# A change to a kernel

A Trainium2 kernel in raw Bass. Each change is traced through the code before it is run; then its result is given, and at the end why.

## The inputs

From the reference program:

~~~python
kernel_name = 'mk_conv_preact_d2_conv_nhwc256_80073b'
_drawn_inputs = setup_inputs
def setup_inputs(seed: int = 0):
    np.random.seed(seed)
    _w = jnp.asarray
    def _rec_inputs():
        import jax
        import jax.numpy as jnp
        _gk = jax.random.key(seed)
        x = -0.000125 + 0.9999 * jax.random.normal(jax.random.fold_in(_gk, 1), (8, 128, 128, 256), jnp.float32)
        return x
    x = _rec_inputs()
    def _L0_conv_setup():
        import jax, jax.numpy as jnp
        import numpy as np
        B, H, W, C = (8, 128, 128, 256)
        key = jax.random.key(seed)
        k1, k2 = jax.random.split(key)
        x = jax.random.normal(k1, (B, H, W, C), dtype=jnp.float32)
        gamma = jax.random.normal(k2, (), dtype=jnp.float32)
        return {'x': x, 'gamma': gamma}
    _L0_conv_all = _L0_conv_setup()
    _L0_conv_in = {k: v for k, v in _L0_conv_all.items() if k in ('gamma', )}
    del _L0_conv_all
    def _L1_conv_setup():
        import jax, jax.numpy as jnp
        import numpy as np
        B, H, W, C = (32, 64, 64, 256)
        CROP = 48
        ITER_N = 5
        def _conv2d_same(y, w, b):
            out = jax.lax.conv_general_dilated(y, w, window_strides=(1, 1), padding='SAME', dimension_numbers=('NHWC', 'HWIO', 'NHWC'))
            return out + b
        key = jax.random.key(seed)
        k0, k1, k2 = jax.random.split(key, 3)
        x = jax.random.normal(k0, (B, H, W, C), dtype=jnp.float32)
        w1 = jax.random.normal(k1, (3, 3, C, C), dtype=jnp.float32) * 0.02
        b1 = jnp.zeros((C,), dtype=jnp.float32)
        w2 = jax.random.normal(k2, (3, 3, C, C), dtype=jnp.float32) * 0.02
        b2 = jnp.zeros((C,), dtype=jnp.float32)
        return {'x': x, 'w1': w1, 'b1': b1, 'w2': w2, 'b2': b2}
    _L1_conv_all = _L1_conv_setup()
    _L1_conv_in = {k: v for k, v in _L1_conv_all.items() if k in ('w1', 'b1', 'w2', 'b2', )}
    del _L1_conv_all
    return {
        "x": x,
        "L0_conv_gamma": _L0_conv_in["gamma"],
        "L1_conv_w1": _L1_conv_in["w1"],
        "L1_conv_b1": _L1_conv_in["b1"],
        "L1_conv_w2": _L1_conv_in["w2"],
        "L1_conv_b2": _L1_conv_in["b2"],
    }
def setup_inputs(seed=0):
    import zlib
    import numpy as np
    out = dict(_drawn_inputs(seed))
    spreads = {'L1_conv_b1': (0.0, 0.8), 'L1_conv_b2': (0.0, 0.3)}
    factors = {'L1_conv_w1': 200.0, 'L1_conv_w2': 8.0}
    for name, (base, spread) in spreads.items():
        noise = np.random.default_rng([zlib.crc32(name.encode()), seed]).standard_normal(out[name].shape)
        drawn = base * np.exp(spread * noise) if base else spread * noise
        out[name] = jnp.asarray(drawn.astype(out[name].dtype))
    for name, factor in factors.items():
        out[name] = (out[name] * factor).astype(out[name].dtype)
    return out
~~~

## The kernel

This version passes the check below. Parts that the changes do not touch are left out, as marked.

~~~python
import concourse.bass as bass
from concourse import mybir
from contextlib import ExitStack
f32 = mybir.dt.float32
f16 = mybir.dt.float16
ALU = mybir.AluOpType
ACT = mybir.ActivationFunctionType
AX = mybir.AxisListType
B, H, W_, C = 8, 128, 128, 256
N = H * W_
P = 128
KB = C // P
GN = C // 32
CROP = 48
CR0 = (H - CROP) // 2
M = CROP * CROP
NJ = M // C
NS_ITER = 5
EPS = 1e-5
CT = 8
CHUNKS = N // (P * CT)
AG = 4
XA = 4
CYC_A = CHUNKS // XA
GPC = XA * CT // AG
AG_PER_CHUNK = CT // AG
HL = 4
H_AHEAD, L_AHEAD = HL - 1, HL - 2
POOL_ALONE, POOL_BESIDE = (0, 1, 3, 4, 6), (0, 1, 2, 3, 4, 5, 6, 7)
DVE_ALONE, DVE_BESIDE = (tuple(q for q in range(GPC) if q not in pool) for pool in (POOL_ALONE, POOL_BESIDE))
XC = 4
CG = CT // 2
FIRST_LOADS = (3, 5, 7, 9)
CROP_LOADS = (11, 13)
GRAN = CHUNKS * CG
GCYC = XC * CG
TB = 2
HT = 4
OB = 2
AHEAD = 2
CW = 2 * CROP
CTILES = M // CW
UPX = 3 * CW
UNITS = M // UPX
UROWS = UPX // NJ
CROPMM = [(jj, m) for jj in range((NJ + 1) // 2) for m in range(KB)]
FIRST = [("gram", 0), ("sums", 2), ("assemble", 1), ("mirror", 1)] + [("crop", 1)] * UNITS + [
    ("means", 1), ("stats", 2), ("rows", 1), ("outer", 1), ("scores", 1), ("maxima", 1), ("exp", 1), ("softmax", 1), ("scale", 1),
    ("matrix", 1), ("split", 1), ("weights", 3), ("squares", 3), ("stats1", 3)] + [("crop_product", 1)] * len(CROPMM) + [
    ("cov", 2)]
FIRST[0] = ("gram", GRAN - sum(c for _, c in FIRST))
SECOND = [("cov_assemble", 1), ("cov_mirror", 1), ("trace", 2), ("normal", 1)] + [("zy", 1), ("tyz", 1)] * (NS_ITER - 2) + [
    ("zv", 2), ("w1", 1), ("alpha", 2), ("gate", 0)]
NAMES = [name for name, _ in FIRST + SECOND]
STEADY = [(c, 0) for _, c in FIRST] + [(0, a) for _, a in SECOND]
A_IN_STEADY = sum(a for _, a in STEADY)
assert A_IN_STEADY % GPC == 0, A_IN_STEADY
A_AT = {"crop": 4, "means": 1, "rows": 1, "maxima": 1, "softmax": 1, "weights": 2, "squares": 1, "stats1": 1,
        "crop_product": 4, "cov": 1, "cov_assemble": 1, "cov_mirror": 1, "trace": 1, "normal": 1,
        "zy": 3, "tyz": 3, "zv": 2, "w1": 1, "alpha": 1, "gate": 1}
def spread(totals):
    plan = []
    for i, name in enumerate(NAMES):
        n, seen, total = NAMES.count(name), NAMES[:i].count(name), totals.get(name, 0)
        plan.append(total * (seen + 1) // n - total * seen // n)
    return plan
OPENING = [(0, a) for a in spread(A_AT)]
assert sum(a for _, a in OPENING) == CYC_A * GPC
LAST = [1] * (len(SECOND) - 1) + [0]
CLOSING = [(c - sum(LAST) * (name == "gram"), 0) for name, c in FIRST] + [(c, 0) for c in LAST]
assert all(min(counts) >= 0 for counts in STEADY + CLOSING)
DVE_LINKS = 45
A_CYCLES_BESIDE = A_IN_STEADY // GPC
def adds_before(b, alone, beside):
    steady = A_CYCLES_BESIDE * beside + (CYC_A - A_CYCLES_BESIDE) * alone + 1
    first_two = CYC_A * (alone + beside) + 2
    if isinstance(b, int) and b < 2:
        return b * (CYC_A * alone + 1)
    return b * steady + (first_two - 2 * steady)
def adds_in_cycle(b, i, alone, beside):
    before = adds_before(b, alone, beside) + i * alone
    return before if isinstance(b, int) and b == 0 else before + A_CYCLES_BESIDE * (beside - alone)
def gsums_before(i, j=0):
    n = sum(1 if jj == 0 else min(2, NJ - 2 * jj) for jj, _ in CROPMM[:i])
    return n + j
def filling(plan, c_step, a_step, a_ahead=0):
    at = [0, 0, 0]
    def a_run(g):
        if g + a_ahead < CYC_A * GPC:
            a_step(g + a_ahead)
    def fill(stage):
        assert NAMES[at[0]] == stage, (NAMES[at[0]], stage)
        for kind, step in ((0, c_step), (1, a_run)):
            for _ in range(plan[at[0]][kind]):
                step(at[1 + kind])
                at[1 + kind] += 1
        at[0] += 1
        if at[2] == 0 and at[0] + 1 < len(plan) and plan[at[0] + 1][1] and not any(a for _, a in plan[:at[0] + 1]):
            for first in range(a_ahead):
                a_step(first)
    return fill
def build(nc, x, gamma, w1, b1, w2, b2, out):
    x_chunks = x.rearrange("b h w c -> (b h w) c").rearrange("(n p t) c -> n p (t c)", p=P, t=CT)
    out_chunks = out.rearrange("b h w c -> (b h w) c").rearrange("(n p t) c -> n p (t c)", p=P, t=CT)
    x_crop = x[:, CR0:CR0 + CROP, CR0:CR0 + CROP, :].rearrange("b (t r) w c -> b r w t c", r=2)
    tap = [w[1, 1, :, :].rearrange("(k p) n -> p k n", p=P) for w in (w1, w2)]
    ctx = ExitStack()
    with ctx:
        def sb(name, shape, dt=f32):
            return ctx.enter_context(nc.sbuf_tensor(name, shape, dt))
        def sem(name):
            return ctx.enter_context(nc.semaphore(name))
        xa = sb("xa", [P, XA, CT * C])
        hl = sb("hl", [P, HL, AG, 2 * C], f16)
        accp = sb("accp", [P, AG * C])
        accd = sb("accd", [P, AG * C])
        xc = sb("xc", [P, XC, CT * C])
        hT = sb("hT", [P, HT, 2, 2, P], f16)
        lT = sb("lT", [P, HT, 2, 2, P], f16)
        ob = sb("ob", [P, OB, CT * C])
        wf = sb("wf", [P, KB, 2, C], f16)
        beta = sb("beta", [P, C])
        gsum = sb("gsum", [P, KB, C])
        xcr = sb("xcr", [CW, CTILES, C])
        xcT = sb("xcT", [P, KB, 2, M], f16)
        ghl = sb("ghl", [P, KB, NJ, 2, C], f16)
        g32 = sb("g32", [P, 2, 2 * C])
        Sx = sb("Sx", [P, KB, C + 2])
        S, rhs2 = Sx[:, :, 0:C], Sx[:, :, C:C + 2]
        Cm = sb("Cm", [P, KB, C])
        V = sb("V", [P, KB, C])
        Wm = sb("Wm", [P, KB, C])
        wsp = sb("wsp", [P, KB, 2, C], f16)
        prod = sb("prod", [P, KB, C])
        e0 = prod[:, :, :].rearrange("p k c -> p (k c)")
        YZ = sb("YZ", [P, KB, 2, C])
        e1 = YZ[:, 0, :, :].rearrange("p a c -> p (a c)")[:, 0:3 * P]
        Tm = V
        dg = g32[:, :, :].rearrange("p a (n c) -> p (a n) c", c=P)[:, 0:3 * KB, :].rearrange("p (n k) c -> p n k c", k=KB)
        ident = sb("ident", [P, P])
        i15 = sb("i15", [P, KB, C])
        onesf = sb("onesf", [P, P])
        zero16 = sb("zero16", [P, 2 * C], f16)
# ... lines 144 to 179 left out
        def bank(name):
            return ctx.enter_context(nc.psum_tensor(name, [P, 512], f32))
        P0, P1, MA, MB = bank("P0"), bank("P1"), bank("MA"), bank("MB")
        TP = [bank(f"TP{i}") for i in range(TB)]
        OP = [bank(f"OP{i}") for i in range(TB)]
        def cov_banks(a_of, c_of):
            return (P0, P1) if c_of is not None else (TP[0], TP[1])
        const_in = sem("const_in")
        const_ok = sem("const_ok")
# ... lines 189 to 205 left out
        e = {n: sem("e_" + n) for n in (
            "gram e0 e1 tdone s01 mirror acc sbc st gst ve r dg rows means expo den wsp_h wsp wdone wT_ps wT proj "
            "st1 gst1 ve1 r1 nb1 cov e0c e1c tdonec s01c mirrorc td sc trps tr sq z0 y0ps y0 "
            "v1 zvps y0c w1ps z2 ez ab dg2 rows2 wfh wf crop_free").split()}
        block = ctx.enter_context(nc.Block())
        @block.sync
        def _(sp):
            def load_a(n4, g, first=False):
                if not first:
                    free = sp.snap(n4 * 2 + 2 * (g + 1))
                    sp.wait_ge(l_done, free)
                    sp.wait_ge(xa_free_pool, free)
                sp.dma_start(xa[:, g % XA, :], x_chunks[n4 + g]).then_inc(xa_in[g % XA], 16)
            def load_cycles(b, lo, hi):
                with sp.Fori(lo, hi) as i:
                    n4 = sp.snap(b * CHUNKS + i * XA)
                    for s in range(XA):
                        load_a(n4, s)
            def load_crop(b, r):
                if not isinstance(b, int) or b > 0:
                    sp.wait_ge(e["crop_free"], b)
                sp.dma_start(xcr[r * CROP:(r + 1) * CROP, :, :], x_crop[b, r]).then_inc(crop_in, 16)
            def load_c(b, c):
                sp.wait_ge(t_done, b * GRAN + (c + 1) * CG)
                sp.dma_start(xc[:, c % XC, :], x_chunks[b * CHUNKS + c]).then_inc(xc_in[c % XC], 16)
            def store(b, c):
                complete = sp.snap(b * (GRAN // 2) + ((c + 1) * CG // 2 + 1))
                sp.wait_ge(even_done, complete)
                sp.wait_ge(odd_done, complete)
                sp.dma_start(out_chunks[b * CHUNKS + c], ob[:, c % OB, :]).then_inc(stored[c % OB], 16)
# ... lines 236 to 244 left out
            load_a(0, 3, first=True)
            load_cycles(0, 1, CYC_A)
            for r in range(2):
                load_crop(0, r)
            load_cycles(1, 0, 1)
            for r in range(2):
                load_crop(1, r)
            load_cycles(1, 1, CYC_A)
            for c in range(XC):
                load_c(0, c)
            with sp.Fori(1, B - 1) as b:
# ... lines 256 to 265 left out
                for s in range(XA):
                    load_a(ba * CHUNKS + 2 * XA, s)
                    load_c(b, s)
                load_cycles(ba, 3, CYC_A)
            for b in (B - 2, B - 1):
                for c in range(CHUNKS):
# ... lines 272 to 279 left out
        def _(pool):
# ... lines 281 to 296 left out
            pool.sem_inc(odd_done, 1)
            def add_group(before, b64, g, sums):
                cyc, q = divmod(g, GPC)
                if q not in sums:
                    return
                k, s = sums.index(q), q // 2
                done = cyc * len(sums) + k + 1
                pool.wait_ge(xa_in[s], b64 + 16 * (cyc + 1))
                pool.wait_ge(accp_done, before + done)
                grp_x = xa[:, s, (q % 2) * AG * C:(q % 2 + 1) * AG * C]
                nc.gpsimd.tensor_tensor(accp[:, :], accp[:, :], grp_x, ALU.add).then_inc(accp_done, 1)
                if k + 1 == len(sums) or sums[k + 1] // 2 != s:
                    pool.wait_ge(accp_done, before + (done + 1))
                    pool.sem_inc(xa_free_pool, AG_PER_CHUNK)
            def cycles(b, lo, hi):
                with pool.Fori(lo, hi) as i:
                    before = pool.snap(adds_in_cycle(b, i, len(POOL_ALONE), len(POOL_BESIDE)))
                    b64 = pool.snap(b * (CYC_A * 16) + i * 16)
                    for q in range(GPC):
                        add_group(before, b64, q, POOL_ALONE)
            def add_beta(h0, g):
                if g % 2 == 0:
                    return
                c, i = divmod(g, CG)
                pool.wait_ge(copied, h0 + (g // 2 + 2))
                dst = ob[:, c % OB, 2 * i * C:(2 * i + 2) * C].rearrange("p (t c) -> p t c", t=2)
                nc.gpsimd.tensor_tensor(dst, dst, beta[:, :].rearrange("p (a c) -> p a c", a=1).broadcast_to([P, 2, C]),
                                        ALU.add).then_inc(odd_done, 1)
            def pass_c(b):
                pool.wait_ge(e["ab"], b + 1)
                with pool.Fori(0, GRAN // GCYC) as i:
                    h0 = pool.snap(b * (GRAN // 2) + i * (GCYC // 2))
                    for g in range(GCYC):
                        add_beta(h0, g)
            def middle(b, n1, plan, c_of=None, a_of=None):
                if c_of is not None:
                    pool.wait_ge(e["ab"], b)
                    h0 = pool.snap(c_of * (GRAN // 2))
                bcm = pool.snap(b * len(CROPMM))
                if a_of is not None:
                    before = pool.snap(adds_before(a_of, len(POOL_ALONE), len(POOL_BESIDE)))
                    b64 = pool.snap(a_of * (CYC_A * 16))
                fill = filling(plan, lambda g: add_beta(h0, g), lambda g: add_group(before, b64, g, POOL_BESIDE))
                for stage in ["gram", "sums", "assemble", "mirror"] + ["crop"] * UNITS:
                    fill(stage)
                pool.wait_ge(e["ve"], n1)
                nc.gpsimd.tensor_tensor(cc[:, 0, :], ve[:, :], nhalf[:, :], ALU.pow).then_inc(e["r"], 1)
                for stage in NAMES[NAMES.index("means"):NAMES.index("squares")]:
                    fill(stage)
                pool.wait_ge(e["ve1"], n1)
                nc.gpsimd.tensor_tensor(r1[:, :], ve[:, :], nhalf[:, :], ALU.pow).then_inc(e["r1"], 1)
                fill("squares")
                fill("stats1")
                for i, (jj, m) in enumerate(CROPMM):
                    pool.wait_ge(g32_done, bcm + (i + 1))
                    gs = gsum[:, m, :]
                    for j in range(min(2, NJ - 2 * jj)):
                        src = g32[:, i % 2, j * C:(j + 1) * C]
                        if jj == 0 and j == 0:
                            nc.gpsimd.tensor_tensor(gs, src, g32[:, i % 2, C:2 * C], ALU.add).then_inc(gs_done, 1)
                        elif jj:
                            pool.wait_ge(gs_done, b * (2 * (NJ - 1)) + gsums_before(i, j))
                            nc.gpsimd.tensor_tensor(gs, gs, src, ALU.add).then_inc(gs_done, 1)
                    fill("crop_product")
                fill("cov")
                fill("cov_assemble")
                fill("cov_mirror")
                pool.wait_ge(e["tr"], n1)
                nc.gpsimd.tensor_tensor(sq[:, :], tr[:, :], half[:, :], ALU.pow).then_inc(e["sq"], 1)
                for stage in NAMES[NAMES.index("trace"):]:
                    fill(stage)
            cycles(0, 0, CYC_A)
            middle(0, 1, OPENING, a_of=1)
            with pool.Fori(1, B - 1) as b:
                ba = pool.snap(b + 1)
                middle(b, ba, STEADY, c_of=pool.snap(b - 1), a_of=ba)
                cycles(ba, A_CYCLES_BESIDE, CYC_A)
            middle(B - 1, B, CLOSING, c_of=B - 2)
            pass_c(B - 1)
        @block.scalar
        def _(act):
            act.sem_inc(gh_done, 2)
            act.sem_inc(copied, 1)
            def split_group(b32, b64, g):
                cyc, q = divmod(g, GPC)
                s = q // 2
                act.wait_ge(xa_in[s], b64 + 16 * (cyc + 1))
                act.wait_ge(hl_free, b32 + (g + 1))
                src = xa[:, s, (q % 2) * AG * C:(q % 2 + 1) * AG * C].rearrange("p (t c) -> p t c", t=AG)
                nc.scalar.activation(hl[:, q % HL, :, 0:C], src, ACT.Copy).then_inc(h_done, 1)
            def cycles(b, lo, hi, ahead):
                def cycle(i, end):
                    b32 = act.snap(b * (CYC_A * GPC) + i * GPC)
                    b64 = act.snap(b * (CYC_A * 16) + i * 16)
                    for q in range(ahead, end):
                        split_group(b32, b64, q)
                with act.Fori(lo, hi - 1) as i:
                    cycle(i, GPC + ahead)
                cycle(hi - 1, GPC)
            def split_t(g0, g):
                act.wait_ge(t_done, g0 + (g + 1 + GCYC))
                act.wait_ge(o_done, g0 + (g + 1))
                nc.scalar.activation(hT[:, g % HT].rearrange("p k t c -> p (k t c)"), TP[g % TB][:, :],
                                     ACT.Copy).then_inc(hT_done, 1)
            def evacuate(g0, s16, g):
                if g % 2 == 0:
                    return
                c, i = divmod(g, CG)
                if i == 1:
                    act.wait_ge(stored[c % OB], s16 + 16 * (c // OB + 1))
                act.wait_ge(o_done, g0 + (g + 1 + HT))
                nc.scalar.activation(ob[:, c % OB, 2 * i * C:(2 * i + 2) * C], OP[g % TB][:, :],
                                     ACT.Copy).then_inc(copied, 1)
            def pass_c(b):
# ... lines 411 to 421 left out
                for g in range(GCYC):
                    if g + AHEAD < GCYC:
                        split_t(g0, g + AHEAD)
                    evacuate(g0, s16, g)
            def middle(b, n1, plan, c_of=None, a_of=None):
                b16 = act.snap(b * 2 * UNITS)
                bcm = act.snap(b * len(CROPMM))
                bns = act.snap(b * (NS_ITER - 2))
                if a_of is not None:
                    b32 = act.snap(a_of * (CYC_A * GPC))
                    b64 = act.snap(a_of * (CYC_A * 16))
                if c_of is not None:
                    g0 = act.snap(c_of * GRAN)
                    s16 = act.snap(c_of * (CHUNKS // OB * 16))
                    for g in range(AHEAD):
                        split_t(g0, g)
                def c_step(g):
                    if g + AHEAD < GRAN:
                        split_t(g0, g + AHEAD)
                    evacuate(g0, s16, g)
                filler = filling(plan, c_step, lambda g: split_group(b32, b64, g), H_AHEAD)
                act.wait_ge(e["gram"], n1)
                if c_of is not None:
                    act.wait_ge(e["ab"], b)
                nc.scalar.activation(e0[:, :], P0[:, :], ACT.Copy).then_inc(e["e0"], 1)
                filler("gram")
                filler("sums")
                filler("assemble")
                act.wait_ge(e["mirror"], n1)
                nc.scalar.activation(S[:, 1, 0:P], MB[:, 384:512], ACT.Copy).then_inc(e["s01"], 1)
                filler("mirror")
                for u in range(UNITS):
                    for k in range(KB):
                        act.wait_ge(crop_t, b16 + (2 * u + k + 1))
                        nc.scalar.activation(
                            xcT[:, k, 0, :].rearrange("p (j c) -> p j c", j=NJ)[:, :, u * UROWS:(u + 1) * UROWS],
                            (MA, MB)[k][:, 0:UPX].rearrange("p (c j) -> p j c", j=NJ), ACT.Copy).then_inc(crop_h, 1)
                    filler("crop")
                for stage in ("means", "stats", "rows", "outer", "scores", "maxima"):
                    filler(stage)
                act.wait_ge(e["expo"], n1)
# ... lines 463 to 465 left out
                last.then_inc(e["den"], 1)
                for stage in ("exp", "softmax", "scale", "matrix"):
                    filler(stage)
                act.wait_ge(e["wdone"], n1)
                nc.scalar.activation(wsp[:, :, 0, :], Wm[:, :, :], ACT.Copy).then_inc(e["wsp_h"], 1)
                filler("split")
                act.wait_ge(e["wT_ps"], n1)
                nc.scalar.activation(prod[:, :, :].rearrange("p k c -> p (k c)"), cov_banks(a_of, c_of)[1][:, :],
                                     ACT.Copy).then_inc(e["wT"], 1)
                filler("weights")
                filler("squares")
                filler("stats1")
                act.wait_ge(e["nb1"], n1)
                for i, (jj, m) in enumerate(CROPMM):
                    n = min(2, NJ - 2 * jj) * C
                    act.wait_ge(cm_done, bcm + (i + 1))
                    act.wait_ge(ghl_done, bcm + (i + 1))
                    if i >= 2:
                        act.wait_ge(gs_done, b * (2 * (NJ - 1)) + gsums_before(i - 1))
                    nc.scalar.activation(g32[:, i % 2, 0:n], (MA, MB)[m][:, 0:n], ACT.Identity,
                                         bias=nb1[:, m:m + 1], scale=r1[:, m:m + 1]).then_inc(g32_done, 1)
                    nc.scalar.activation(ghl[:, m, 2 * jj:2 * jj + n // C, 0, :],
                                         (MA, MB)[m][:, 0:n].rearrange("p (j c) -> p j c", c=C), ACT.Identity,
                                         bias=nb1[:, m:m + 1], scale=r1[:, m:m + 1]).then_inc(gh_done, 1)
                    filler("crop_product")
                act.wait_ge(e["cov"], n1)
                nc.scalar.activation(e0[:, :], cov_banks(a_of, c_of)[0][:, :], ACT.Copy).then_inc(e["e0c"], 1)
                filler("cov")
                filler("cov_assemble")
                act.wait_ge(e["mirrorc"], n1)
                nc.scalar.activation(S[:, 1, 0:P], MB[:, 384:512], ACT.Copy).then_inc(e["s01c"], 1)
                filler("cov_mirror")
                filler("trace")
                act.wait_ge(e["y0ps"], n1)
                nc.scalar.activation(YZ[:, :, 0, :], MA[:, :].rearrange("p (k c) -> p k c", k=KB),
                                     ACT.Copy).then_inc(e["y0"], 1)
                filler("normal")
                for i in range(NS_ITER - 2):
                    filler("zy")
                    act.wait_ge(tyz_done, bns + (i + 1))
                    nc.scalar.activation(YZ[:, 0].rearrange("p a c -> p (a c)"), MA[:, :], ACT.Copy).then_inc(yz_act, 1)
                    filler("tyz")
                filler("zv")
                act.wait_ge(e["z2"], n1)
                nc.scalar.activation(ez[:, :], z2[:, :], ACT.Exp, scale=-1.0).then_inc(e["ez"], 1)
                filler("w1")
                filler("alpha")
                act.wait_ge(e["wfh"], n1)
                act.wait_ge(o_done, b * GRAN + HT)
                nc.scalar.activation(wf[:, :, 0, :], prod[:, :, :], ACT.Copy).then_inc(e["wf"], 1)
                filler("gate")
            cycles(0, 0, CYC_A, 0)
            act.wait_ge(w2_ps, 1)
            nc.scalar.activation(gam[:, :], MA[:, 0:1], ACT.Copy).then_inc(w2_ok, 1)
            nc.scalar.activation(w2r[:, :, :].rearrange("p k c -> p (k c)"), MB[:, :], ACT.Copy).then_inc(w2_ok, 1)
            middle(0, 1, OPENING, a_of=1)
            with act.Fori(1, B - 1) as b:
                ba = act.snap(b + 1)
                middle(b, ba, STEADY, c_of=act.snap(b - 1), a_of=ba)
                cycles(ba, A_CYCLES_BESIDE, CYC_A, H_AHEAD)
            middle(B - 1, B, CLOSING, c_of=B - 2)
            pass_c(B - 1)
        @block.vector
        def _(dve):
# ... lines 530 to 543 left out
            def clear_sums():
                nc.vector.memset(accp[:, :], 0.0).then_inc(accp_done, 1)
                nc.vector.memset(accd[:, :], 0.0).then_inc(accd_done, 1)
            def split_group(b32, b64, before, g, sums):
                cyc, q = divmod(g, GPC)
                s = q // 2
                done = cyc * len(sums) + sum(z < q for z in sums) + 1
                grp_x = xa[:, s, (q % 2) * AG * C:(q % 2 + 1) * AG * C]
                if q in sums:
                    dve.wait_ge(xa_in[s], b64 + 16 * (cyc + 1))
                    dve.wait_ge(accd_done, before + done)
                    nc.vector.tensor_tensor(accd[:, :], accd[:, :], grp_x, ALU.add).then_inc(accd_done, 1)
                dve.wait_ge(h_done, b32 + (g + 1))
                nc.vector.tensor_tensor(hl[:, q % HL, :, C:2 * C], grp_x.rearrange("p (t c) -> p t c", t=AG),
                                        hl[:, q % HL, :, 0:C], ALU.subtract).then_inc(l_done, 1)
            def cycles(b, lo, hi, ahead):
                def cycle(i, end):
                    b32 = dve.snap(b * (CYC_A * GPC) + i * GPC)
                    b64 = dve.snap(b * (CYC_A * 16) + i * 16)
                    before = dve.snap(adds_in_cycle(b, i, len(DVE_ALONE), len(DVE_BESIDE)))
                    for q in range(ahead, end):
                        split_group(b32, b64, before, q, DVE_ALONE)
                with dve.Fori(lo, hi - 1) as i:
                    cycle(i, GPC + ahead)
                cycle(hi - 1, GPC)
            def split_t(g0, g):
                dve.wait_ge(hT_done, g0 + (g + 1))
                sub = nc.vector.tensor_tensor(lT[:, g % HT].rearrange("p k t c -> p (k t c)"), TP[g % TB][:, :],
                                              hT[:, g % HT].rearrange("p k t c -> p (k t c)"), ALU.subtract)
                sub.then_inc(lT_done, 1)
            def evacuate(g0, s16, g):
                if g % 2:
                    return
                c, i = divmod(g, CG)
                if i == 0:
                    dve.wait_ge(stored[c % OB], s16 + 16 * (c // OB + 1))
                dve.wait_ge(o_done, g0 + (g + 1 + HT))
                dst = ob[:, c % OB, 2 * i * C:(2 * i + 2) * C].rearrange("p (t c) -> p t c", t=2)
                nc.vector.tensor_tensor(dst, OP[g % TB][:, :].rearrange("p (t c) -> p t c", t=2),
                                        beta[:, :].rearrange("p (a c) -> p a c", a=1).broadcast_to([P, 2, C]),
                                        ALU.add).then_inc(even_done, 1)
            def pass_c(b):
# ... lines 586 to 597 left out
                for g in range(GCYC):
                    if g + AHEAD < GCYC:
                        split_t(g0, g + AHEAD)
                    evacuate(g0, s16, g)
            def middle(b, n1, plan, c_of=None, a_of=None):
                if a_of is not None:
                    b32 = dve.snap(a_of * (CYC_A * GPC))
                    b64 = dve.snap(a_of * (CYC_A * 16))
                    before = dve.snap(adds_before(a_of, len(DVE_ALONE), len(DVE_BESIDE)))
                    before_alone = dve.snap(adds_in_cycle(a_of, 0, len(DVE_ALONE), len(DVE_BESIDE)))
                if c_of is not None:
                    dve.wait_ge(e["ab"], b)
                    g0 = dve.snap(c_of * GRAN)
# ... lines 611 to 613 left out
                def c_step(g):
                    if g + AHEAD < GRAN:
                        split_t(g0, g + AHEAD)
                    evacuate(g0, s16, g)
                def a_step(g):
                    if g < sum(a for _, a in plan):
                        split_group(b32, b64, before, g, DVE_BESIDE)
                    else:
                        split_group(b32, b64, before_alone, g, DVE_ALONE)
                filler = filling(plan, c_step, a_step, L_AHEAD)
                b16 = dve.snap(b * 2 * UNITS)
                bcm = dve.snap(b * len(CROPMM))
                bns = dve.snap(b * (NS_ITER - 2))
                b0 = dve.snap(b * DVE_LINKS)
                links = [0]
                def link(ins):
                    links[0] += 1
                    ins.then_inc(dve_link, 1)
                    dve.wait_ge(dve_link, b0 + links[0])
                tt, ts, stt = nc.vector.tensor_tensor, nc.vector.tensor_scalar, nc.vector.scalar_tensor_tensor
                cp = nc.vector.tensor_copy
                def diag(dst, ps, junk=0):
                    for k in range(KB):
                        last = nc.vector.tensor_tensor_reduce(out=Tm[:, k, junk:junk + P], in0=ps[k], in1=ident[:, :], scale=1.0,
                                                              scalar=0.0, op0=ALU.mult, op1=ALU.add,
                                                              accum_out=dst[:, k:k + 1])
                    return last
                def row_products(dst, row, matrix, junk):
                    return nc.vector.tensor_tensor_reduce(out=junk, in0=row, in1=matrix, scale=1.0, scalar=0.0,
                                                          op0=ALU.mult, op1=ALU.add, accum_out=dst)
                def stationary(cols):
                    return tt(dg[:, 2], onesf[:, :].rearrange("p (a c) -> p a c", a=1).broadcast_to([P, KB, P]),
                              cols.rearrange("p (n a) -> p n a", a=1).broadcast_to([P, KB, P]), ALU.mult)
                def diagonals(cols, n):
                    return tt(dg[:, 0:n].rearrange("p n k c -> p (n k) c"),
                              ident[:, :].rearrange("p (a c) -> p a c", a=1).broadcast_to([P, n * KB, P]),
                              cols.rearrange("p (n a) -> p n a", a=1).broadcast_to([P, n * KB, P]), ALU.mult)
                def assemble(e0n, tn, dn):
                    dve.wait_ge(e[e0n], n1)
                    tt(S[:, 0, :], e0[:, 0:C], e0[:, C:2 * C], ALU.add)
                    link(tt(S[:, 1, P:C], e1[:, 0:P], e1[:, 2 * P:3 * P], ALU.add))
                    dve.wait_ge(e[tn], n1)
                    tt(S[:, 0, :], S[:, 0, :], MB[:, 0:C], ALU.add)
                    tt(S[:, 1, P:C], S[:, 1, P:C], MB[:, C:3 * P], ALU.add).then_inc(e[dn], 1)
                dve.wait_ge(e["gram"], n1)
                cp(e1[:, :], P1[:, 0:3 * P]).then_inc(e["e1"], 1)
                dve.wait_ge(accp_done, adds_before(n1, len(POOL_ALONE), len(POOL_BESIDE)))
                dve.wait_ge(accd_done, adds_before(n1, len(DVE_ALONE), len(DVE_BESIDE)))
                link(tt(accd[:, :], accd[:, :], accp[:, :], ALU.add))
                filler("gram")
                link(tt(accd[:, 0:2 * C], accd[:, 0:2 * C], accd[:, 2 * C:4 * C], ALU.add))
                tt(accd[:, 0:C], accd[:, 0:C], accd[:, C:2 * C], ALU.add).then_inc(e["acc"], 1)
                filler("sums")
                dve.wait_ge(e["e1"], n1)
                assemble("e0", "tdone", "st")
                filler("assemble")
                dve.wait_ge(e["sbc"], n1)
                dve.wait_ge(e["st"], n1)
# ... lines 672 to 675 left out
                cp(rhs2[:, :, 1], st[:, 0:2])
                if a_of is not None:
                    clear_sums()
                filler("mirror")
                for u in range(UNITS):
                    for k in range(KB):
                        dve.wait_ge(crop_h, b16 + (2 * u + k + 1))
                        cols = slice(u * UROWS, (u + 1) * UROWS)
                        tt(xcT[:, k, 1, :].rearrange("p (j c) -> p j c", j=NJ)[:, :, cols],
                           (MA, MB)[k][:, 0:UPX].rearrange("p (c j) -> p j c", j=NJ),
                           xcT[:, k, 0, :].rearrange("p (j c) -> p j c", j=NJ)[:, :, cols],
                           ALU.subtract).then_inc(crop_l, 1)
                    filler("crop")
                dve.wait_ge(e["means"], n1)
                link(cp(gst[:, :], MA[:, 256:260]))
                link(tt(tmp[:, :], gst[:, 0:2], gst[:, 0:2], ALU.mult))
# ... lines 692 to 696 left out
                link(stt(out=cc[:, 2, :], in0=gst[:, 0:2], scalar=-float(N), in1=st[:, 0:2], op0=ALU.mult, op1=ALU.add))
                filler("means")
                dve.wait_ge(e["r"], n1)
                diagonals(cc[:, :, :].rearrange("p n k -> p (n k)"), 3).then_inc(e["dg"], 1)
                filler("stats")
                dve.wait_ge(e["rows"], n1)
                dve.wait_ge(e["s01"], n1)
                for k in range(KB):
                    last = stt(out=Cm[:, k, :], in0=MB[:, C:2 * C], scalar=ncc[:, 0, k:k + 1], in1=S[:, k, :],
                               op0=ALU.mult, op1=ALU.add)
                link(last)
                filler("rows")
                for k in range(KB):
                    last = stt(out=Cm[:, k, :], in0=MA[:, 0:C], scalar=ncc[:, 1, k:k + 1], in1=Cm[:, k, :],
                               op0=ALU.mult, op1=ALU.add)
                link(last)
                filler("outer")
                for k in range(KB):
                    last = stt(out=Cm[:, k, :], in0=Cm[:, k, :], scalar=cc[:, 0, k:k + 1], in1=MB[:, 0:C],
                               op0=ALU.mult, op1=ALU.mult)
                link(last)
                filler("scores")
                link(nc.vector.reduce_max(tmp[:, :], Cm[:, :, :], AX.X))
                ts(nmx[:, :], tmp[:, :], -1.0, None, ALU.mult).then_inc(e["expo"], 1)
                filler("maxima")
                filler("exp")
                dve.wait_ge(e["den"], n1)
                link(nc.vector.reciprocal(tmp[:, :], den[:, :]))
# ... lines 725 to 727 left out
                link(last)
                filler("softmax")
                for k in range(KB):
                    dv = V[:, k, k * P:(k + 1) * P]
                    last = stt(out=dv, in0=ident[:, :], scalar=cc[:, 0, k:k + 1], in1=dv, op0=ALU.mult, op1=ALU.add)
                link(last)
                filler("scale")
                link(cp(Wm[:, :, :], V[:, :, :]))
                for k in range(KB):
                    dw = Wm[:, k, k * P:(k + 1) * P]
                    last = tt(dw, dw, ident[:, :], ALU.add)
                last.then_inc(e["wdone"], 1)
                filler("matrix")
                filler("split")
                dve.wait_ge(e["wsp_h"], n1)
                tt(wsp[:, :, 1, :], Wm[:, :, :], wsp[:, :, 0, :], ALU.subtract).then_inc(e["wsp"], 1)
# ... lines 744 to 755 left out
                stt(out=st1[:, 2:4], in0=sqs[:, :], scalar=1.0 / N, in1=tmp[:, :], op0=ALU.mult,
                    op1=ALU.add).then_inc(e["st1"], 1)
                filler("weights")
                dve.wait_ge(e["gst1"], n1)
                link(cp(gst1[:, :], MA[:, 256:260]))
# ... lines 761 to 763 left out
                link(tt(acol[:, :], bcol[:, :], gst1[:, 0:2], ALU.subtract))
                filler("squares")
                dve.wait_ge(e["r1"], n1)
                tt(nb1[:, :], acol[:, :], r1[:, :], ALU.mult).then_inc(e["nb1"], 1)
                filler("stats1")
                for i, (jj, m) in enumerate(CROPMM):
                    nj = min(2, NJ - 2 * jj)
                    src = g32[:, i % 2, 0:nj * C].rearrange("p (j c) -> p j c", j=nj)
                    dve.wait_ge(g32_done, bcm + (i + 1))
                    dve.wait_ge(gh_done, bcm + (i + 1 + 2))
                    tt(ghl[:, m, 2 * jj:2 * jj + nj, 1, :], src, ghl[:, m, 2 * jj:2 * jj + nj, 0, :],
                       ALU.subtract).then_inc(ghl_done, 1)
                    filler("crop_product")
                dve.wait_ge(e["cov"], n1)
                cp(e1[:, :], cov_banks(a_of, c_of)[1][:, 0:3 * P]).then_inc(e["e1c"], 1)
                link(diag(sc, [MA[:, k * P:(k + 1) * P] for k in range(KB)]))
                link(ts(nsc[:, :], sc[:, :], -1.0 / M, None, ALU.mult))
                filler("cov")
                dve.wait_ge(e["e1c"], n1)
                assemble("e0c", "tdonec", "sc")
                filler("cov_assemble")
                dve.wait_ge(e["s01c"], n1)
                dve.wait_ge(e["sc"], n1)
# ... lines 787 to 790 left out
                diag(td, [S[:, k, k * P:(k + 1) * P] for k in range(KB)]).then_inc(e["td"], 1)
                filler("cov_mirror")
                dve.wait_ge(e["trps"], n1)
                link(nc.vector.reduce_sum(tr[:, :], MA[:, 256:258], AX.X))
# ... lines 795 to 797 left out
                stt(out=YZ[:, :, 1, :], in0=Cm[:, :, :], scalar=-0.5, in1=i15[:, :, :], op0=ALU.mult,
                    op1=ALU.add).then_inc(e["z0"], 1)
                filler("trace")
                filler("normal")
                for i in range(NS_ITER - 2):
                    dve.wait_ge(zy_done, bns + (i + 1))
                    stt(out=Tm[:, :, :], in0=MB[:, :].rearrange("p (k c) -> p k c", k=KB), scalar=-0.5,
                        in1=i15[:, :, :], op0=ALU.mult, op1=ALU.add).then_inc(t_ready, 1)
                    filler("zy")
                    dve.wait_ge(tyz_done, bns + (i + 1))
                    cp(YZ[:, 1].rearrange("p a c -> p (a c)"), MB[:, :]).then_inc(yz_dve, 1)
                    if i < NS_ITER - 3:
                        filler("tyz")
                dve.wait_ge(yz_act, bns + (NS_ITER - 2))
                dve.wait_ge(yz_dve, bns + (NS_ITER - 2))
                link(nc.vector.reduce_sum(v1[:, :], YZ[:, :, 0, :], AX.X))
                stationary(v1[:, :]).then_inc(e["v1"], 1)
                filler("tyz")
                dve.wait_ge(e["zvps"], n1)
                for k in range(KB):
# ... lines 818 to 822 left out
                stationary(tmp[:, :]).then_inc(e["y0c"], 1)
                filler("zv")
                dve.wait_ge(e["w1ps"], n1)
                link(tt(Tm[:, 0, :], MA[:, 0:C], b1r[:, :], ALU.add))
# ... lines 827 to 830 left out
                tt(z2[:, :], tmp[:, :], b2c[:, :], ALU.add).then_inc(e["z2"], 1)
                filler("w1")
                dve.wait_ge(e["ez"], n1)
                link(ts(tmp[:, :], ez[:, :], 1.0, None, ALU.add))
# ... lines 835 to 840 left out
                diagonals(ab[:, :, :].rearrange("p n k -> p (n k)"), 2).then_inc(e["dg2"], 1)
                filler("alpha")
                dve.wait_ge(e["rows2"], n1)
                tt(prod[:, :, :], Wm[:, :, :], MB[:, 0:C].rearrange("p (a c) -> p a c", a=1).broadcast_to([P, KB, C]),
# ... lines 845 to 849 left out
                tt(wf[:, :, 1, :], prod[:, :, :], wf[:, :, 0, :], ALU.subtract).then_inc(e["ab"], 1)
                filler("gate")
                assert links[0] == DVE_LINKS, links[0]
            clear_sums()
            cycles(0, 0, CYC_A, 0)
            dve.wait_ge(const_in, 4 * 16)
            dve.wait_ge(w2_ok, 2)
            middle(0, 1, OPENING, a_of=1)
            with dve.Fori(1, B - 1) as b:
                ba = dve.snap(b + 1)
                middle(b, ba, STEADY, c_of=dve.snap(b - 1), a_of=ba)
                cycles(ba, A_CYCLES_BESIDE, CYC_A, L_AHEAD)
            middle(B - 1, B, CLOSING, c_of=B - 2)
            pass_c(B - 1)
        @block.tensor
        def _(pe):
# ... lines 866 to 870 left out
            def transposed(ps, src):
                for m in range(KB):
                    for k in range(KB):
                        last = nc.tensor.transpose(ps[:, (KB * m + k) * P:(KB * m + k + 1) * P],
                                                   src[:, k, m * P:(m + 1) * P], ident[:, :])
                return last
            def zero(ps, n, first, last):
                return mm(ps[:, 0:n], zero16[:, 0:P], zero16[:, 0:n], start=first, stop=last)
            def open_gram():
                zero(P0, 2 * C, True, False)
                zero(P1, 3 * P, True, False)
            def close_gram():
                zero(P0, 2 * C, False, True)
                zero(P1, 3 * P, False, True).then_inc(e["gram"], 1)
            def gram_group(b32, g):
                pe.wait_ge(l_done, b32 + (g + 1 + AG_PER_CHUNK * XA))
                for t in range(AG):
                    h = hl[:, g % HL, t, :]
                    mm(P0[:, :], h[:, 0:P], h, start=False, stop=False)
                    last = mm(P1[:, 0:3 * P], h[:, P:C], h[:, P:2 * C], start=False, stop=False)
                last.then_inc(hl_free, 1)
            def cycles(b, lo, hi):
                with pe.Fori(lo, hi) as i:
                    b32 = pe.snap(b * (CYC_A * GPC) + i * GPC)
                    for q in range(GPC):
                        gram_group(b32, q)
            def transposes(g0, c16, g):
                c, i = divmod(g, CG)
                if i == 0:
                    pe.wait_ge(xc_in[c % XC], c16 + 16 * (c // XC + 1))
                pe.wait_ge(lT_done, g0 + (g + 1))
                for k in range(KB):
                    for t in range(2):
                        src = xc[:, c % XC, (2 * i + t) * C + k * P:(2 * i + t) * C + (k + 1) * P]
                        last = nc.tensor.transpose(TP[g % TB][:, (2 * k + t) * P:(2 * k + t + 1) * P], src, ident[:, :])
                last.then_inc(t_done, 1)
            def products(g0, h0, g):
                pe.wait_ge(lT_done, g0 + (g + 1 + TB))
                pe.wait_ge(copied if g % 2 else even_done, h0 + (g // 2 + 1))
                for t in range(2):
                    o = OP[g % TB][:, t * C:(t + 1) * C]
                    terms = [(a, k, w) for k in range(KB) for a, w in ((hT, 0), (hT, 1), (lT, 0))]
                    for n, (a, k, w) in enumerate(terms):
                        last = mm(o, a[:, g % HT, k, t, :], wf[:, k, w, :], start=(n == 0), stop=(n + 1 == len(terms)))
                last.then_inc(o_done, 1)
            def c_ready(n1):
                pe.wait_ge(e["ab"], n1)
# ... lines 918 to 936 left out
            def mat(dst, lhs, rhs, w=C):
                for m in range(KB):
                    for k in range(KB):
                        last = mm(dst(m), lhs(k)[:, m * P:(m + 1) * P], rhs(k), start=(k == 0), stop=(k == KB - 1))
                return last
            def mirror(e0n, e1n, tn, sn, mn, n1, filler, stage, between):
                tr = nc.tensor.transpose
                pe.wait_ge(e[e0n], n1)
                pe.wait_ge(e[e1n], n1)
                tr(MB[:, 0:P], e0[:, C:C + P], ident[:, :])
                tr(MB[:, P:2 * P], e1[:, P:2 * P], ident[:, :])
                tr(MB[:, 2 * P:3 * P], e1[:, 2 * P:3 * P], ident[:, :]).then_inc(e[tn], 1)
                between()
                filler(stage)
                pe.wait_ge(e[sn], n1)
                tr(MB[:, 3 * P:4 * P], S[:, 0, P:C], ident[:, :]).then_inc(e[mn], 1)
            def middle(b, n1, plan, c_of=None, a_of=None):
                if a_of is not None:
                    b32 = pe.snap(a_of * (CYC_A * GPC))
# ... lines 956 to 962 left out
                def c_step(g):
                    if g + AHEAD < GRAN:
                        transposes(g0, c16, g + AHEAD)
                    products(g0, h0, g)
                def a_step(g):
                    if g == 0:
                        pe.wait_ge(e["e0"], n1)
                        pe.wait_ge(e["e1"], n1)
                        open_gram()
                    gram_group(b32, g)
# ... lines 973 to 978 left out
                def channel_sums():
                    pe.wait_ge(e["acc"], n1)
                    mm(MA[:, 0:C], onesf[:, :], accd[:, 0:C], start=True, stop=True).then_inc(e["sbc"], 1)
# ... lines 982 to 986 left out
                for u in range(UNITS):
# ... lines 988 to 993 left out
                    filler("crop")
                pe.wait_ge(crop_l, b16 + (2 * UNITS + 2))
                pe.sem_inc(e["crop_free"], 1)
                pe.wait_ge(e["gst"], n1)
                mm(MA[:, C:C + 4], grp[:, :], st1[:, :], start=True, stop=True).then_inc(e["means"], 1)
                filler("means")
                filler("stats")
                pe.wait_ge(e["dg"], n1)
                mm(MB[:, :], onesf[:, :], dg[:, 0:2].rearrange("p n k c -> p (n k c)"), start=True, stop=True)
                mm(MA[:, 0:C], onesf[:, :], dg[:, 2].rearrange("p k c -> p (k c)"), start=True,
                   stop=True).then_inc(e["rows"], 1)
                for stage in NAMES[NAMES.index("rows"):NAMES.index("weights")]:
                    filler(stage)
# ... lines 1007 to 1016 left out
                for i, (jj, m) in enumerate(CROPMM):
# ... lines 1018 to 1024 left out
                    filler("crop_product")
                pe.wait_ge(ghl_done, bcm + (len(CROPMM) + 2))
                pe.wait_ge(gh_done, bcm + (len(CROPMM) + 2))
                q0, q1 = cov_banks(a_of, c_of)
                pe.wait_ge(e["wT"], n1)
# ... lines 1030 to 1036 left out
                for k in range(KB):
                    last = mm(MA[:, 0:C], onesf[:, :], gsum[:, k, :], start=(k == 0), stop=(k == KB - 1))
                last.then_inc(e["cov"], 1)
                filler("cov")
                mirror("e0c", "e1c", "tdonec", "sc", "mirrorc", n1, filler, "cov_assemble", lambda: None)
# ... lines 1042 to 1090 left out
_INS = ["x", "L0_conv_gamma", "L1_conv_w1", "L1_conv_b1", "L1_conv_w2", "L1_conv_b2"]
def kernel(**inputs):
# ... lines 1093 to 1098 left out
    for name in _INS:
# ... lines 1100 to 1103 left out
        args.append(nc.dram_tensor(f"in_{name}", a.shape, _mybir.dt.from_np(a.dtype), kind="ExternalInput").ap())
    args.append(nc.dram_tensor("out_0", (B, H, W_, C), f32, kind="ExternalOutput").ap())
# ... lines 1106 to 1109 left out
~~~

## The check

Each version is built for the chip and then run in the instruction-level simulator with its race detector on. The run must end, and the outputs must be finite and agree with the reference within bounds. A version can fail by a data race, a semaphore race, a deadlock, NaN or inf, wrong values, a read of memory that it has not written, or a refusal by the build. The simulator fills memory that was never written with NaN and refuses most reads of bytes that still belong to an earlier tile.

## Change 1, to the kernel above

~~~diff
--- before.py
+++ after.py
@@ -44,31 +44,36 @@
 UNITS = M // UPX
 UROWS = UPX // NJ
 CROPMM = [(jj, m) for jj in range((NJ + 1) // 2) for m in range(KB)]
-FIRST = [("gram", 0), ("sums", 2), ("assemble", 1), ("mirror", 1)] + [("crop", 1)] * UNITS + [
-    ("means", 1), ("stats", 2), ("rows", 1), ("outer", 1), ("scores", 1), ("maxima", 1), ("exp", 1), ("softmax", 1), ("scale", 1),
-    ("matrix", 1), ("split", 1), ("weights", 3), ("squares", 3), ("stats1", 3)] + [("crop_product", 1)] * len(CROPMM) + [
-    ("cov", 2)]
-FIRST[0] = ("gram", GRAN - sum(c for _, c in FIRST))
-SECOND = [("cov_assemble", 1), ("cov_mirror", 1), ("trace", 2), ("normal", 1)] + [("zy", 1), ("tyz", 1)] * (NS_ITER - 2) + [
-    ("zv", 2), ("w1", 1), ("alpha", 2), ("gate", 0)]
-NAMES = [name for name, _ in FIRST + SECOND]
-STEADY = [(c, 0) for _, c in FIRST] + [(0, a) for _, a in SECOND]
-A_IN_STEADY = sum(a for _, a in STEADY)
-assert A_IN_STEADY % GPC == 0, A_IN_STEADY
-A_AT = {"crop": 4, "means": 1, "rows": 1, "maxima": 1, "softmax": 1, "weights": 2, "squares": 1, "stats1": 1,
-        "crop_product": 4, "cov": 1, "cov_assemble": 1, "cov_mirror": 1, "trace": 1, "normal": 1,
-        "zy": 3, "tyz": 3, "zv": 2, "w1": 1, "alpha": 1, "gate": 1}
+FIRST = ["gram", "sums", "assemble", "mirror"] + ["crop"] * UNITS + [
+    "means", "stats", "rows", "outer", "scores", "maxima", "exp", "softmax", "scale", "matrix", "split", "weights", "squares",
+    "stats1"] + ["crop_product"] * len(CROPMM) + ["cov"]
+SECOND = ["cov_assemble", "cov_mirror", "trace", "normal"] + ["zy", "tyz"] * (NS_ITER - 2) + ["zv", "w1", "alpha", "gate"]
+NAMES = FIRST + SECOND
+STEADY_C = {"sums": 2, "assemble": 1, "mirror": 1, "crop": UNITS, "means": 1, "stats": 2, "rows": 1, "outer": 1, "scores": 1,
+            "maxima": 1, "exp": 1, "softmax": 1, "scale": 1, "matrix": 1, "split": 1, "weights": 3, "squares": 3,
+            "stats1": 3, "crop_product": len(CROPMM), "cov": 2}
+STEADY_A = {"cov_assemble": 1, "cov_mirror": 1, "trace": 2, "normal": 1, "zy": 3, "tyz": 3, "zv": 2, "w1": 1, "alpha": 2}
+OPENING_A = {"assemble": 1, "mirror": 1, "crop": 4, "means": 1, "rows": 1, "maxima": 1, "softmax": 1, "weights": 2, "squares": 1,
+             "stats1": 1, "crop_product": 3, "cov_assemble": 1, "cov_mirror": 1, "trace": 1, "normal": 1, "zy": 3, "tyz": 3,
+             "zv": 2, "w1": 1, "alpha": 1, "gate": 1}
+CLOSING_C = {"sums": 2, "assemble": 1, "mirror": 1, "crop": UNITS, "means": 1, "stats": 2, "rows": 1, "outer": 1, "scores": 1,
+             "maxima": 1, "exp": 1, "softmax": 1, "scale": 1, "matrix": 1, "split": 1, "weights": 3, "squares": 3,
+             "stats1": 3, "crop_product": len(CROPMM), "cov": 2, "cov_assemble": 1, "cov_mirror": 1, "trace": 1,
+             "normal": 1, "zy": 3, "tyz": 3, "zv": 1, "w1": 1, "alpha": 1}
 def spread(totals):
     plan = []
     for i, name in enumerate(NAMES):
         n, seen, total = NAMES.count(name), NAMES[:i].count(name), totals.get(name, 0)
         plan.append(total * (seen + 1) // n - total * seen // n)
     return plan
-OPENING = [(0, a) for a in spread(A_AT)]
-assert sum(a for _, a in OPENING) == CYC_A * GPC
-LAST = [1] * (len(SECOND) - 1) + [0]
-CLOSING = [(c - sum(LAST) * (name == "gram"), 0) for name, c in FIRST] + [(c, 0) for c in LAST]
-assert all(min(counts) >= 0 for counts in STEADY + CLOSING)
+def all_of_c(totals):
+    assert "gram" not in totals and sum(totals.values()) <= GRAN
+    return spread({"gram": GRAN - sum(totals.values()), **totals})
+STEADY = list(zip(all_of_c(STEADY_C), spread(STEADY_A)))
+OPENING = [(0, a) for a in spread(OPENING_A)]
+CLOSING = [(c, 0) for c in all_of_c(CLOSING_C)]
+A_IN_STEADY = sum(STEADY_A.values())
+assert A_IN_STEADY % GPC == 0 and sum(OPENING_A.values()) == CYC_A * GPC
 DVE_LINKS = 45
 A_CYCLES_BESIDE = A_IN_STEADY // GPC
 def adds_before(b, alone, beside):
@@ -85,6 +90,8 @@
     return n + j
 def filling(plan, c_step, a_step, a_ahead=0):
     at = [0, 0, 0]
+    first_a = next((i for i, (_, a) in enumerate(plan) if a), -1)
+    assert first_a != 0 and first_a != 1
     def a_run(g):
         if g + a_ahead < CYC_A * GPC:
             a_step(g + a_ahead)
@@ -95,7 +102,7 @@
                 step(at[1 + kind])
                 at[1 + kind] += 1
         at[0] += 1
-        if at[2] == 0 and at[0] + 1 < len(plan) and plan[at[0] + 1][1] and not any(a for _, a in plan[:at[0] + 1]):
+        if at[0] == first_a - 2:
             for first in range(a_ahead):
                 a_step(first)
     return fill
~~~

### Trace

1. The diff in order.
   - Hunk 1: `FIRST` and `SECOND` become plain name lists. `STEADY_C`, `STEADY_A`, `OPENING_A` and `CLOSING_C` hold the totals, `spread` and `all_of_c` turn them into per-stage counts, and the asserts are rewritten. This decides where every engine issues pass-C granules (TP, OP, hT, lT, ob) and pass-A groups (xa, hl, accp, accd, P0, P1).
   - Hunk 2: `filling` computes `first_a` once and asserts that it is neither 0 nor 1.
   - Hunk 3: the test that issues the `a_ahead` first groups becomes `at[0] == first_a - 2`. It touches h_done, l_done and hl_free through `split_group` on the scalar and vector engines.

2. Constants. CHUNKS = 16384/1024 = 16, GPC = 4*8/4 = 8, CYC_A = 4, GRAN = 64, NJ = 9, UNITS = 24/3 = 8, and CROPMM has 5*2 = 10 entries. NAMES by index: gram 0, sums 1, assemble 2, mirror 3, crop 4 to 11, means 12 to stats1 25, crop_product 26 to 35, cov 36, cov_assemble 37, and 14 names in SECOND ending with gate at 50.

3. Does the STEADY plan keep its counts? C totals: 2+1+1+8 = 12, means to split 12, weights/squares/stats1 9, crop_product 10, cov 2, which gives 45, so gram gets 19. The old list gave 64-45 = 19 too. For A: 1+1+2+1+3+3+2+1+2 = 16, the old sum, and 16 % 8 = 0. `spread` gives zy and tyz one each over three occurrences. The STEADY counts are identical, and A_CYCLES_BESIDE stays 2.

4. CLOSING: 45 plus 1+1+1+1+3+3+1+1+1 = 13 is 58, so gram gets 6. The old form was 19 minus 13 = 6, with ones in all of SECOND except gate. It is identical and holds no A, so `first_a` is -1 and the target is -3, which is never reached. No ahead groups are wanted there, so that is right.

5. OPENING: assemble 1, mirror 1, crop 4, means 1, rows 1, maxima 1, softmax 1, weights 2, squares 1, stats1 1 and crop_product 3 make 17. Four more stages make 21, zy and tyz 27, zv 2, w1 1, alpha 1 and gate 1 make 32 = CYC_A*GPC. The assert passes. What changed is placement: group 0 now falls at assemble, index 2, where before it fell at the second crop stage, index 5.

6. Is index 2 too early for the accumulators? With a_of=1 Pool's group 0 waits `accp_done >= before + 1`. adds_before(1,5,8) is 4*5+1 = 21, so the bound is 22. The initial clear and 20 adds give 21, and the 22nd comes only from `clear_sums()` in the vector engine's middle, which follows `filler("assemble")`. The vector engine's own DVE_BESIDE is empty, so it adds nothing here. Pool would simply pause, provided the vector engine gets past assemble.

7. Is it too early for P0 and P1? The tensor engine's a_step at g=0 waits on e0 and e1 before `open_gram()`, and those increments come from the copies that read P0 and P1. The banks are guarded, so no bank race is opened.

8. Now the prefix trigger. The old condition was evaluated after `at[0] += 1` and required A in `plan[at[0]+1]` with none before it, thus at[0] == first_a-1. For the old OPENING that is at[0] = 4, before crop index 4; for STEADY it is 36. The new condition is at[0] == first_a-2. For STEADY this is 35: one stage earlier, with the same groups issued.

9. For the new OPENING first_a is 2: gram and sums have 0, and assemble has 1*1//1 - 0 = 1. The assert rejects only 0 and 1, so it passes. The target is 0. In `fill`, `at[0] += 1` runs before the test, so the first tested value is 1. Does the test ever hold? The tested values are 1, 2, 3 and so on, never 0. The loop `for first in range(a_ahead)` is therefore never run in middle(0).

10. Consequence on the scalar engine, with H_AHEAD = 3. Groups 0, 1 and 2 of batch 1 are never issued. At assemble, `a_run(0)` calls `a_step(3)`: `split_group(b32=32, b64=64, 3)` waits xa_in[1] >= 80 and hl_free >= 36. The 36 is the initial credit plus batch 0's 32 groups. The increment giving that credit is in unprinted lines, but the passing code needs 4: its batch 0 group g waits g+1 over 4 slots. It then writes hl slot 3 and raises h_done from 32 to 33.

11. Consequence on the vector engine, with L_AHEAD = 2. At assemble `a_run(0)` calls `a_step(2)`, since 2 < 32, hence `split_group` with g=2, which waits `h_done >= 32 + 3 = 35`. The count is at most 33 after the scalar engine's group 3. The vector engine stops inside `filler("assemble")`, before any l_done increment for batch 1.

12. Can the scalar engine supply two more? Its next stage code first waits `e["mirror"]`. That increment is in the tensor engine's `mirror()`, after `filler(stage)` for assemble. That filler runs `gram_group(32, 0)`, which waits l_done >= 32+1+8 = 41. The 8 is the initial credit implied by `AG_PER_CHUNK * XA`; batch 0 brings it to 40. The 41st increment must come from the vector engine, which is waiting for h_done 35.

13. The cycle is: vector waits for scalar (h_done 35 with 33 present), scalar waits for tensor (e["mirror"]), tensor waits for vector (l_done 41 with 40 present). Even if the mirror wait were passed, the scalar engine's group 4 would need hl_free 37, which also depends on that gram_group.

14. Could an unprinted line break it? Parts of kernel, middle and pass_c are left out, and are not guessed at. The printed `split_group` functions are where h_done and l_done rise in pass A, and exactly three scalar calls and two vector calls are missing from middle(0). No printed path makes them up.

15. Does another failure come first? Batch 0's `cycles(0, 0, CYC_A, 0)` use no filling. Up to assemble, the gram and sums fillers are empty in OPENING. The scalar write of hl slot 3 is ordered behind batch 0's reads by hl_free, and its xa slot 1 read is behind xa_in[1]. No race or unwritten read appears before the stop. The STEADY shift to index 35 comes after this point and is not reached.

16. Weighing: the count tables are sound, and the accumulator and bank hand-offs close by waits. The never-true trigger for first_a = 2 is certain on every schedule and stops batch 0's middle at assemble. The forecast is a deadlock among the vector, scalar and tensor engines.

Verdict before the run: it deadlocks (chance of passing: 2 in 100).

### Result

The version deadlocked.

~~~text
DeadlockException: Deadlock detected!
simulate(): machine quiescent with 42 timeline(s) still parked — deadlock:
  core 0 I-136: parked on SemWait { wait: SyncWait { sync_type: semaphore, id: 197, ant_name: Some("e_crop_free"), wait_mode: sem_ge_imm, wait_value: Some(1), wait_reg: None }, receive_overhead_ns: 0 }
  core 0 I-1729: parked on SemWait { wait: SyncWait { sync_type: semaphore, id: 149, ant_name: Some("e_mirror"), wait_mode: sem_ge_imm, wait_value: Some(1), wait_reg: None }, receive_overhead_ns: 8 }
  core 0 I-3482: parked on SemWait { wait: SyncWait { sync_type: semaphore, id: 111, ant_name: Some("h_done"), wait_mode: sem_ge_imm, wait_value: Some(35), wait_reg: None }, receive_overhead_ns: 7 }
  core 0 I-5482: parked on SemWait { wait: SyncWait { sync_type: semaphore, id: 112, ant_name: Some("l_done"), wait_mode: sem_ge_imm, wait_value: Some(41), wait_reg: None }, receive_overhead_ns: 29 }
[cut]
~~~

## Trying a fix

Step 9 found it: first_a - 2 is 0, never tested after the increment. Hence e_mirror 1, h_done 35 and l_done 41 stay unmet (steps 10 to 13), and e_crop_free 1 downstream. Testing first_a - 1 restores the look-ahead and matches the assert's excluded values 0 and 1.

~~~diff
--- before.py
+++ after.py
@@ -103,5 +103,5 @@
                 at[1 + kind] += 1
         at[0] += 1
-        if at[0] == first_a - 2:
+        if at[0] == first_a - 1:
             for first in range(a_ahead):
                 a_step(first)
~~~

After gram's fill, scalar issues groups 0 to 2 and vector 0 and 1, so h_done can reach 35 and l_done 41. STEADY regains trigger 36; CLOSING never matches. The new risk is earlier OPENING work: scalar group 8 needs a load behind crop_free, but runs after its last crop_h, so the tensor engine can release it. Pool's group 0 waits for the vector clear. Left-out tensor lines are the remaining doubt. Chance of passing: 93 in 100.

The patched version passed the check.

The pass confirms that the omitted look-ahead was the fault and that the printed waits for the earlier `OPENING` groups are met in the simulator; the patched version was not run on a chip. It cures the fault and adds no wait beyond those in the restored `split_group` calls. The new tables and the earlier groups at assemble stay. It gives up the earlier prefix of `STEADY`, whose place at 35 no run reached.

## Why change 1 failed

The deciding rule comes from the code: a wait passes only if its increments are issued. `a_run` adds `a_ahead` whether or not the prefix loop has run, so a prefix that is missed is never made up. Before the change, `plan[at[0] + 1][1]` was tested after the increment, which fired one stage before `first_a`: at 4 for the old `OPENING` and at 36 for `STEADY`. A chip would hang too (not run); the Trainium skill's page on debugging hangs lists unsatisfiable semaphore waits as a cause.

The trace in hindsight. Steps 9 to 13 decided it, and they hold. The message bears out the three waits that they named and the two values that the trace gave. The result settles the doubt in step 14: no left-out line supplied the missing calls. Steps 10 and 12 rested on inferred initial credits (`hl_free` 4, `l_done` 8), and the unprinted first call of `mirror()` also lay behind step 12. The message confirms the target of the tensor engine's wait, while neither initial value is printed. The patched version passed with the other parts of the change in place, which agrees with steps 3 to 7 on the tables and hand-offs.

To carry over. When a prologue trigger compares a counter with a computed target, list the values the counter has at the test and check, for every plan that needs the prologue, that the target is among them; here an increment before the test and an assert allowing `first_a` of 2 left target 0 unreachable.
